# A change to a kernel

A Trainium2 kernel in Tile for eight cores. Each change is traced through the code before it is run; then its result is given, and at the end why.

## The inputs

From the reference program:

~~~python
kernel_name = 'mk_seq_preln_d1_jaxref_r4_d73c2d'
_drawn_inputs = setup_float32
def setup_float32(seed: int=0):
    np.random.seed(seed)
    _w = jnp.asarray
    def _L0_attn_setup():
        import jax, jax.numpy as jnp
        import numpy as np
        D_MODEL = 256
        NUM_HEADS = 16
        B, S = (1, 1024)
        key = jax.random.key(0)
        kx, kq, kk, kv, ko = jax.random.split(key, 5)
        std = (1.0 / D_MODEL) ** 0.5
        def trunc(k):
            return std * jax.random.truncated_normal(k, -3.0, 3.0, (D_MODEL, D_MODEL), dtype=jnp.float32)
        return {'x': jax.random.normal(kx, (B, S, D_MODEL), dtype=jnp.float32), 'W_Q': trunc(kq), 'W_K': trunc(kk), 'W_V': trunc(kv), 'W_O': trunc(ko)}
    _L0_attn_in = _L0_attn_setup()
    def _L0_ffn_setup():
        import jax, jax.numpy as jnp
        import numpy as np
        HIDDEN = 256
        MOE_FF = 128
        SHARED_FF = 704
        NUM_EXPERTS = 16
        TOP_K = 2
        NORM_TOPK = True
        key = jax.random.key(0)
        ks = jax.random.split(key, 8)
        s = 0.02
        return {'layer_input': jax.random.normal(ks[0], (1, 512, HIDDEN), dtype=jnp.float32), 'gate_w': jax.random.normal(ks[1], (NUM_EXPERTS, HIDDEN), dtype=jnp.float32) * s, 'w_gate_up': jax.random.normal(ks[2], (NUM_EXPERTS, HIDDEN, 2 * MOE_FF), dtype=jnp.float32) * s, 'w_down': jax.random.normal(ks[3], (NUM_EXPERTS, MOE_FF, HIDDEN), dtype=jnp.float32) * s, 'shared_w_gate': jax.random.normal(ks[4], (SHARED_FF, HIDDEN), dtype=jnp.float32) * s, 'shared_w_up': jax.random.normal(ks[5], (SHARED_FF, HIDDEN), dtype=jnp.float32) * s, 'shared_w_down': jax.random.normal(ks[6], (HIDDEN, SHARED_FF), dtype=jnp.float32) * s, 'shared_gate_w': jax.random.normal(ks[7], (1, HIDDEN), dtype=jnp.float32) * s}
    _L0_ffn_in = _L0_ffn_setup()
    _d = {'L0_attn_x': _L0_attn_in['x'], 'L0_attn_W_Q': _L0_attn_in['W_Q'], 'L0_attn_W_K': _L0_attn_in['W_K'], 'L0_attn_W_V': _L0_attn_in['W_V'], 'L0_attn_W_O': _L0_attn_in['W_O'], 'L0_ffn_gate_w': _L0_ffn_in['gate_w'], 'L0_ffn_w_gate_up': _L0_ffn_in['w_gate_up'], 'L0_ffn_w_down': _L0_ffn_in['w_down'], 'L0_ffn_shared_w_gate': _L0_ffn_in['shared_w_gate'], 'L0_ffn_shared_w_up': _L0_ffn_in['shared_w_up'], 'L0_ffn_shared_w_down': _L0_ffn_in['shared_w_down'], 'L0_ffn_shared_gate_w': _L0_ffn_in['shared_gate_w']}
    _x0 = _d['L0_attn_x']
    _d['L0_attn_x'] = jax.random.normal(jax.random.fold_in(jax.random.key(0), 1), (8, 512, 256), dtype=_x0.dtype)
    del _x0
    return _d
def setup_float32(seed=0):
    import zlib
    import numpy as np
    out = dict(_drawn_inputs(seed))
    spreads = {}
    factors = {'L0_ffn_gate_w': 7.261,
     'L0_ffn_w_gate_up': 6.734,
     'L0_ffn_w_down': 6.73,
     'L0_ffn_shared_w_gate': 4.117,
     'L0_ffn_shared_w_up': 4.06,
     'L0_ffn_shared_w_down': 4.078,
     'L0_ffn_shared_gate_w': 8.0}
    for name, (base, spread) in spreads.items():
        noise = np.random.default_rng([zlib.crc32(name.encode()), seed]).standard_normal(out[name].shape)
        drawn = base * np.exp(spread * noise) if base else spread * noise
        out[name] = jnp.asarray(drawn.astype(out[name].dtype))
    for name, factor in factors.items():
        out[name] = (out[name] * factor).astype(out[name].dtype)
    return out
def setup_inputs():
    return {k: jnp.asarray(v).astype(jnp.bfloat16) for k, v in setup_float32(0).items()}
~~~

## The kernel

This version passes the check below.

~~~python
from contextlib import ExitStack
import concourse.bass as bass
import concourse.tile as tile
from concourse import mybir
from concourse.masks import make_identity
BF = mybir.dt.bfloat16
HF = mybir.dt.float16
F32 = mybir.dt.float32
ALU = mybir.AluOpType
ACT = mybir.ActivationFunctionType
P = 128
S = 512
D = 256
NT = 4
H = 16
E = 16
FF = 704
FB = 6
EPS = 1e-5
BIG = 3.0e38
SILU_FROM = 2
def input_shard_spec():
    return {"L0_attn_x": (("core_a", "core_b", "hbm"), None, None)}
class Kernel:
    def __init__(self, tc, ins, outs, ctx):
        self.tc, self.nc, self.ins, self.out = tc, tc.nc, ins, outs[0]
        self.pool = ctx.enter_context(tc.tile_pool(name="main", bufs=1))
        self.wk = ctx.enter_context(tc.tile_pool(name="work", bufs=2))
        self.dram = ctx.enter_context(tc.tile_pool(name="dram", bufs=1, space=bass.MemoryType.DRAM))
        self.ps = ctx.enter_context(tc.tile_pool(name="ps", bufs=1, space=bass.MemoryType.PSUM))
    def sb(self, shape, dt, name):
        return self.pool.tile(shape, dt, name=name)
    def gu(self, shape, dt):
        return self.ps.tile(shape, dt, name="gu", bufs=2)
    def sc(self, shape, dt):
        return self.ps.tile(shape, dt, name="sc", bufs=4)
    def load(self):
        nc, ins, sb = self.nc, self.ins, self.sb
        self.x = sb([P, NT, D], BF, "x")
        nc.sync.dma_start(out=self.x[:], in_=ins["L0_attn_x"][0].rearrange("(i p) d -> p i d", p=P))
        self.wraw = {}
        for k, eng in (("K", nc.scalar), ("Q", nc.scalar), ("V", nc.sync), ("O", nc.sync)):
            t = sb([P, 2, D], BF, "w" + k)
            eng.dma_start(out=t[:], in_=ins["L0_attn_W_" + k].rearrange("(t p) d -> p t d", p=P))
            self.wraw[k] = t
        self.gw = sb([32, D], BF, "gw")
        nc.vector.memset(self.gw[:], 0.0)
        nc.sync.dma_start(out=self.gw[0:E, :], in_=ins["L0_ffn_gate_w"][:, :])
        nc.sync.dma_start(out=self.gw[E : E + 1, :], in_=ins["L0_ffn_shared_gate_w"][:, :])
        self.sgr = sb([P, FB, D], BF, "sgr")
        self.sur = sb([P, FB, D], BF, "sur")
        for t, k in ((self.sgr, "L0_ffn_shared_w_gate"), (self.sur, "L0_ffn_shared_w_up")):
            nc.sync.dma_start(out=t[:, 0:5, :], in_=ins[k][0:640, :].rearrange("(t p) d -> p t d", p=P))
            nc.sync.dma_start(out=t[0:64, 5, :], in_=ins[k][640:FF, :])
        self.sdr = sb([P, 2, FF], BF, "sdr")
        nc.sync.dma_start(out=self.sdr[:], in_=ins["L0_ffn_shared_w_down"].rearrange("(t p) f -> p t f", p=P))
        self.wgu = sb([P, E, 2, 256], BF, "wgu")
        self.wdn = sb([P, E, D], BF, "wdn")
        for q in range(4):
            for e in range(4 * q, 4 * q + 4, 2):
                nc.sync.dma_start(
                    out=self.wgu[:, e : e + 2],
                    in_=ins["L0_ffn_w_gate_up"][e : e + 2].rearrange("e (k p) f -> p e k f", p=P),
                )
            nc.sync.dma_start(
                out=self.wdn[:, 4 * q : 4 * q + 4],
                in_=ins["L0_ffn_w_down"][4 * q : 4 * q + 4].rearrange("e f d -> f e d"),
            )
    def warm(self, n):
        nc = self.nc
        if not hasattr(self, "z"):
            self.z = self.sb([P, 256], BF, "warm")
            nc.vector.memset(self.z[:], 0.0)
        pm = self.ps.tile([P, D], F32, name="acc", bufs=1)
        for _ in range(n):
            nc.tensor.matmul(pm[:], lhsT=self.z[:, 0:P], rhs=self.z[:], start=True, stop=True)
    def constants(self):
        nc, sb = self.nc, self.sb
        self.ident = sb([P, P], BF, "ident")
        make_identity(nc, self.ident[:])
        self.idh = sb([P, P], HF, "idh")
        nc.vector.tensor_copy(self.idh[:], self.ident[:])
        self.mhalf = sb([P, NT], F32, "mhalf")
        nc.vector.memset(self.mhalf[:], -0.5)
        self.eps = sb([P, NT], F32, "eps")
        nc.vector.memset(self.eps[:], EPS)
        self.wqT = sb([P, 2, H, 32], BF, "wqT")
        self.wkT = sb([P, 2, H, 32], BF, "wkT")
        nc.vector.memset(self.wqT[:], 0.0)
        nc.vector.memset(self.wkT[:], 0.0)
        self.vaug = sb([P, NT, H, 17], HF, "vaug")
        nc.vector.memset(self.vaug[:, :, :, 16:17], 1.0)
        self.causal = sb([P, P], BF, "causal")
        nc.gpsimd.memset(self.causal[:], 1.0)
        nc.gpsimd.affine_select(
            out=self.causal[:], in_=self.causal[:], pattern=[[1, P]],
            compare_op=ALU.is_ge, fill=0.0, base=0, channel_multiplier=-1,
        )
        self.sgT = sb([P, 2, FB * P], BF, "sgT")
        self.suT = sb([P, 2, FB * P], BF, "suT")
        self.sdT = sb([P, FB, D], BF, "sdT")
        for t in (self.sgT, self.suT):
            nc.gpsimd.memset(t[:, :, FF:], 0.0)
        nc.gpsimd.memset(self.sdT[64:P, FB - 1, :], 0.0)
        self.rep = [sb([P, 8], F32, f"rep{p}") for p in range(NT)]
        for p in range(NT):
            nc.gpsimd.memset(self.rep[p][:], BIG)
    def stats(self, x, n, tag):
        nc = self.nc
        st = self.wk.tile([P, n, 6], F32, name=tag + "st")
        mv = self.wk.tile([P, n, 2], F32, name=tag + "mv")
        rs = self.wk.tile([P, n], F32, name=tag + "rs")
        for i in range(n):
            nc.vector.bn_stats(out=st[:, i, :], in_=x[:, i, :])
        for i in range(n):
            nc.vector.bn_aggr(out=mv[:, i, :], in_=st[:, i, :])
        nc.gpsimd.tensor_tensor(out=rs[:], in0=mv[:, :, 1], in1=self.eps[:, 0:n], op=ALU.add)
        nc.gpsimd.tensor_tensor(out=rs[:], in0=rs[:], in1=self.mhalf[:, 0:n], op=ALU.pow)
        return mv, rs
    def transposes(self, pt, pieces, ident=None):
        ident = ident or self.ident
        for i, src in pieces:
            r, c = src.shape
            self.nc.tensor.transpose(pt[0:c, i, 0:r], src, ident[0:r, 0:r])
    def ln1(self):
        sb, nc = self.sb, self.nc
        self.stat = [None] * NT
        for lo, hi in ((0, 1), (1, NT)):
            mv, rs = self.stats(self.x[:, lo:hi], hi - lo, f"ln1{lo}")
            for i in range(lo, hi):
                self.stat[i] = (mv[:, i - lo, 0:1], rs[:, i - lo : i - lo + 1])
        self.xn = sb([P, NT, D], HF, "xn")
        self.wvT = sb([P, 2, D], BF, "wvT")
        self.woT = sb([P, 2, D], BF, "woT")
        self.qT = [sb([P, 4, P], HF, f"qT{t}") for t in range(NT)]
        self.kT = [sb([P, 4, P], HF, f"kT{t}") for t in range(NT)]
    def norm1(self, t):
        self.nc.vector.tensor_scalar(
            out=self.xn[:, t, :], in0=self.x[:, t, :], scalar1=self.stat[t][0], scalar2=self.stat[t][1],
            op0=ALU.subtract, op1=ALU.mult,
        )
    def qkv_weights(self, k, alloc):
        nc, w = self.nc, self.wraw[k]
        pt = alloc([P, 8, P], BF)
        self.transposes(pt, [(2 * dk + o, w[:, o, dk * P : (dk + 1) * P]) for dk in range(2) for o in range(2)])
        yield
        if k in "QK":
            dst = self.wqT if k == "Q" else self.wkT
            for dk in range(2):
                nc.scalar.copy(
                    dst[:, dk, :, 0:16], pt[:, 2 * dk : 2 * dk + 2, :].rearrange("p t (h e) -> p (t h) e", e=16)
                )
        else:
            dst = self.wvT if k == "V" else self.woT
            nc.scalar.copy(dst[:].rearrange("p a b -> p (a b)"), pt[:, 0:4, :].rearrange("p a b -> p (a b)"))
        yield
    def qkv(self, t):
        nc, xn = self.nc, self.xn
        pt = self.sc([P, 8, P], HF)
        self.transposes(pt, [(dk, xn[:, t, dk * P : (dk + 1) * P]) for dk in range(2)], self.idh)
        yield
        xnT = self.wk.tile([P, 2, P], HF, name="xnT", bufs=4)
        nc.vector.tensor_copy(xnT[:], pt[:, 0:2, :])
        yield
        for wT, dst in ((self.wkT, self.kT), (self.wqT, self.qT)):
            pm = self.sc([P, 4, P], F32)
            for g in range(4):
                for dk in range(2):
                    nc.tensor.matmul(
                        pm[:, g, :], lhsT=wT[:, dk, 4 * g : 4 * g + 4, :].rearrange("p h e -> p (h e)"),
                        rhs=xnT[:, dk, :], start=dk == 0, stop=dk == 1,
                    )
            if dst is self.qT or t == 1:
                nc.scalar.copy(dst[t][:], pm[:])
            else:
                nc.vector.tensor_copy(dst[t][:], pm[:])
        pm = self.sc([P, S], F32)
        for dk in range(2):
            nc.tensor.matmul(
                pm[:, 0:D], lhsT=xnT[:, dk, :], rhs=self.wvT[:, dk, :], start=dk == 0, stop=dk == 1,
            )
        nc.scalar.copy(self.vaug[:, t, :, 0:16], pm[:, 0:D].rearrange("p (h e) -> p h e", e=16))
        yield
    def gate_weights(self):
        nc = self.nc
        self.gwT = self.sb([P, 2, 32], BF, "gwT")
        pt = self.gu([P, 8, P], BF)
        self.transposes(pt, [(dk, self.gw[:, dk * P : (dk + 1) * P]) for dk in range(2)])
        yield
        nc.vector.tensor_copy(self.gwT[:], pt[:, 0:2, 0:32])
        yield
    def up_weights(self, src, dst, dk):
        pt = self.gu([P, 8, P], BF)
        self.transposes(pt, [(f, src[0 : P if f < 5 else 64, f, dk * P : (dk + 1) * P]) for f in range(FB)])
        yield
        self.nc.vector.tensor_copy(dst[:, dk, 0:FF], pt[:].rearrange("p a b -> p (a b)")[:, 0:FF])
        yield
    def down_weights(self, f0):
        nc = self.nc
        pt = self.sc([P, 8, P], BF)
        self.transposes(
            pt,
            [
                ((f - f0) * 2 + t, self.sdr[:, t, f * P : f * P + (P if f < 5 else 64)])
                for f in range(f0, f0 + 3) for t in range(2)
            ],
        )
        yield
        n = 3 if f0 == 0 else 2
        nc.vector.tensor_copy(
            self.sdT[:, f0 : f0 + n, :].rearrange("p f d -> p (f d)"),
            pt[:, 0 : 2 * n, :].rearrange("p a b -> p (a b)"),
        )
        if f0:
            nc.vector.tensor_copy(self.sdT[0:64, 5, :], pt[0:64, 4:6, :].rearrange("p a b -> p (a b)"))
        yield
    def pairs(self, p):
        gs = {0: 4, 1: 2, 2: 1, 3: 1}[p]
        return gs, [(u, jp) for u in range(4 // gs) for jp in (0, 2)]
    def scores(self, p, m):
        nc = self.nc
        nb = p + 1
        gs, prs = self.pairs(p)
        u, jp = prs[m]
        scs = [self.sc([P, gs, nb, P], F32) for _ in range(2)]
        for gi in range(gs):
            g = u * gs + gi
            for kt in range(nb):
                for j in (jp, jp + 1):
                    r = slice(32 * j, 32 * j + 32)
                    nc.tensor.matmul(
                        scs[j - jp][:, gi, kt, :], lhsT=self.kT[kt][r, g, :], rhs=self.qT[p][r, g, :],
                        start=True, stop=True,
                    )
        pr = self.wk.tile([P, 2, gs, nb, P], BF, name="pr", bufs=4)
        self.pr[p, m] = pr
        for i in range(2):
            nc.scalar.activation(out=pr[:, i], in_=scs[i][:], func=ACT.Exp, scale=0.25)
            if p == 0:
                nc.vector.tensor_tensor(
                    out=pr[:, i, :, p, :], in0=pr[:, i, :, p, :],
                    in1=self.causal[:].unsqueeze(1).to_broadcast([P, gs, P]), op=ALU.mult,
                )
        if p:
            nc.gpsimd.affine_select(
                out=pr[:, :, :, p, :], in_=pr[:, :, :, p, :], pattern=[[0, 2], [0, gs], [1, P]],
                compare_op=ALU.is_ge, fill=0.0, base=0, channel_multiplier=-1,
            )
    def values(self, p, m):
        nc = self.nc
        nb = p + 1
        gs, prs = self.pairs(p)
        u, jp = prs[m]
        if m == 0:
            self.py[p] = self.ps.tile([P, H, 17], F32, name="py")
        py = self.py[p]
        for j in (jp, jp + 1):
            pr = self.pr[p, m][:, j - jp]
            for gi in range(gs):
                h = 4 * (u * gs + gi) + j
                for kt in range(nb):
                    nc.tensor.matmul(
                        py[:, h, :], lhsT=pr[:, gi, kt, :], rhs=self.vaug[:, kt, h, :],
                        start=m == 0 and j == jp and gi == 0 and kt == 0, stop=kt == nb - 1, skip_group_check=True,
                    )
    def chain(self, p):
        nc, wk = self.nc, self.wk
        py = self.py[p]
        rd = wk.tile([P, H], F32, name="rd")
        nc.vector.reciprocal(out=rd[:], in_=py[:, :, 16])
        yn = wk.tile([P, H, 16], HF, name="yn")
        nc.vector.tensor_tensor(
            out=yn[:], in0=py[:, :, 0:16], in1=rd[:].unsqueeze(2).to_broadcast([P, H, 16]), op=ALU.mult
        )
        yield
        yf = yn[:].rearrange("p h e -> p (h e)")
        pt = self.sc([P, 4, P], HF)
        self.transposes(pt, [(dk, yf[:, dk * P : (dk + 1) * P]) for dk in range(2)], self.idh)
        yield
        yT = wk.tile([P, 2, P], HF, name="yT")
        nc.vector.tensor_copy(yT[:], pt[:, 0:2, :])
        yield
        po = self.sc([P, D], F32)
        for g in range(2):
            nc.tensor.matmul(po[:], lhsT=yT[:, g, :], rhs=self.woT[:, g, :], start=g == 0, stop=g == 1)
        yield
        x1 = self.sb([P, 1, D], F32, f"x1_{p}")
        nc.vector.tensor_tensor(out=x1[:, 0, :], in0=po[:], in1=self.x[:, p, :], op=ALU.add)
        mv, rs = self.stats(x1, 1, "ln2")
        yield
        xh = wk.tile([P, D], HF, name="xh")
        nc.vector.tensor_scalar(
            out=xh[:], in0=x1[:, 0, :], scalar1=mv[:, 0, 0:1], scalar2=rs[:, 0:1], op0=ALU.subtract, op1=ALU.mult
        )
        yield
        pt = self.sc([P, 4, P], HF)
        self.transposes(pt, [(dk, xh[:, dk * P : (dk + 1) * P]) for dk in range(2)], self.idh)
        yield
        xT = self.sb([P, 2, P], HF, f"xT_{p}")
        nc.vector.tensor_copy(xT[:], pt[:, 0:2, :])
        w2 = self.sb([P, 2], F32, f"w2_{p}")
        cB = self.sb([P, E, P], BF, f"cB_{p}")
        self.st[p] = (x1, xT, w2, cB)
        yield
        pl = self.sc([P, 32], F32)
        for i in range(2):
            nc.tensor.matmul(pl[:], lhsT=xT[:, i, :], rhs=self.gwT[:, i, :], start=i == 0, stop=i == 1)
        yield
        lg = wk.tile([P, 32], F32, name="lg")
        top = wk.tile([P, 8], F32, name="top")
        mr = wk.tile([P, E], F32, name="mr")
        th = wk.tile([P, 2], F32, name="th")
        tn = wk.tile([P, 1], F32, name="tn")
        m1 = wk.tile([P, E], F32, name="m1")
        cb = wk.tile([P, E], BF, name="cb")
        f = 0.5 if p < SILU_FROM else 1.0
        nc.vector.tensor_copy(lg[:], pl[:])
        nc.vector.max(out=top[:], in_=lg[:, 0:E])
        nc.vector.tensor_tensor(out=lg[:, E + 1 : E + 2], in0=top[:, 1:2], in1=top[:, 0:1], op=ALU.subtract)
        nc.scalar.activation(out=th[:], in_=lg[:, E : E + 2], func=ACT.Tanh, scale=0.5)
        nc.vector.tensor_copy(self.rep[p][:, 0:2], top[:, 0:2])
        nc.vector.match_replace(out=mr[:], in_to_replace=self.rep[p][:], in_values=lg[:, 0:E], imm_value=-BIG)
        yield
        nc.vector.tensor_scalar(
            out=w2[:], in0=th[:], scalar1=0.5 * f, scalar2=0.5 * f, op0=ALU.mult, op1=ALU.add
        )
        nc.vector.tensor_scalar(out=tn[:], in0=th[:, 1:2], scalar1=-f, scalar2=None, op0=ALU.mult)
        nc.vector.tensor_scalar(
            out=mr[:], in0=mr[:], scalar1=-BIG, scalar2=w2[:, 1:2], op0=ALU.is_equal, op1=ALU.mult
        )
        nc.vector.tensor_scalar(
            out=m1[:], in0=lg[:, 0:E], scalar1=top[:, 0:1], scalar2=tn[:, 0:1], op0=ALU.is_equal, op1=ALU.mult
        )
        nc.vector.tensor_tensor(out=cb[:], in0=mr[:], in1=m1[:], op=ALU.add)
        yield
        if p == 0:
            for e in range(0, E, 4):
                pb = self.sc([P, 4, P], F32)
                for i in range(4):
                    nc.tensor.matmul(
                        pb[:, i, :], lhsT=cb[:, e + i : e + i + 1].to_broadcast([P, P]), rhs=self.ident[:],
                        start=True, stop=True,
                    )
                if e % 8:
                    nc.vector.tensor_copy(cB[:, e : e + 4, :], pb[:])
                else:
                    nc.scalar.copy(cB[:, e : e + 4, :], pb[:])
            yield
            return
        pc = self.sc([P, 4, P], BF)
        self.transposes(pc, [(0, cb[:])])
        yield
        cT = wk.tile([E, P], BF, name="cT")
        nc.vector.tensor_copy(cT[:], pc[0:E, 0, :])
        cd = self.dram.tile([E, P], BF, name=f"cd_{p}")
        nc.sync.dma_start(out=cd[:], in_=cT[:])
        nc.sync.dma_start(out=cB[:], in_=cd[:].partition_broadcast(P))
        yield
    UNITS = [("s", 0, 3), ("s", 3, 3)] + [("e", e, 4) for e in range(0, E, 4)]
    def up_mm(self, p, u, gi):
        kind, b, n = self.UNITS[u]
        xT = self.st[p][1]
        ps = (self.sc if p >= SILU_FROM and u % 2 else self.gu)([P, 4, P], F32)
        for i in range(n):
            for dk in range(2):
                if kind == "s":
                    w = (self.sgT, self.suT)[gi][:, dk, (b + i) * P : (b + i + 1) * P]
                else:
                    w = self.wgu[:, b + i, dk, gi * P : (gi + 1) * P]
                self.nc.tensor.matmul(ps[:, i, :], lhsT=w, rhs=xT[:, dk, :], start=dk == 0, stop=dk == 1)
        return ps
    def gate(self, p, u):
        kind, b, n = self.UNITS[u]
        g = self.up_mm(p, u, 0)
        t = self.wk.tile([P, 4, P], BF, name="t", bufs=3)
        if p < SILU_FROM:
            tg = self.wk.tile([P, 4, P], HF, name="tg", bufs=2)
            self.nc.scalar.activation(out=tg[:, 0:n], in_=g[:, 0:n], func=ACT.Tanh, scale=0.5)
            self.nc.vector.scalar_tensor_tensor(
                out=t[:, 0:n], in0=tg[:, 0:n], scalar=1.0, in1=g[:, 0:n], op0=ALU.add, op1=ALU.mult
            )
        else:
            self.nc.scalar.activation(out=t[:, 0:n], in_=g[:, 0:n], func=ACT.Silu)
        self.t[p, u] = t
    def up(self, p, u):
        nc = self.nc
        kind, b, n = self.UNITS[u]
        x1, xT, w2, cB = self.st[p]
        ups = self.up_mm(p, u, 1)
        t = self.t[p, u]
        h = self.wk.tile([P, 4, P], BF, name="h", bufs=3)
        self.h[p, u] = h
        if kind == "s":
            nc.vector.tensor_tensor(out=h[:, 0:n], in0=ups[:, 0:n], in1=t[:, 0:n], op=ALU.mult)
            return
        cu = self.wk.tile([P, 4, P], BF, name="cu", bufs=3)
        nc.vector.tensor_tensor(out=cu[:], in0=ups[:], in1=cB[:, b : b + 4, :], op=ALU.mult)
        for i in (0, 2):
            nc.gpsimd.tensor_tensor(
                out=h[:, i : i + 2], in0=t[:, i : i + 2], in1=cu[:, i : i + 2], op=ALU.mult
            )
    def down(self, p, u, half):
        nc, wk = self.nc, self.wk
        x1, xT, w2, cB = self.st[p]
        kind, b, m = self.UNITS[u]
        h = self.h[p, u]
        if b == 0 and half == 0:
            self.acc = self.ps.tile([P, D], F32, name="acc", bufs=1)
        acc = self.acc
        n = FB if kind == "s" else E
        for i in (range(0, 2), range(2, m))[half]:
            wd = self.sdT[:, b + i, :] if kind == "s" else self.wdn[:, b + i, :]
            nc.tensor.matmul(acc[:], lhsT=h[:, i, :], rhs=wd, start=b + i == 0, stop=b + i == n - 1)
        if half == 1 and kind == "s" and b + m == FB:
            self.r = wk.tile([P, D], F32, name="r")
            nc.vector.scalar_tensor_tensor(
                out=self.r[:], in0=acc[:], scalar=w2[:, 0:1], in1=x1[:, 0, :], op0=ALU.mult, op1=ALU.add
            )
        if half == 1 and kind == "e" and b + m == E:
            self.ob[p] = self.sb([P, D], BF, f"ob_{p}")
            nc.vector.tensor_tensor(out=self.ob[p][:], in0=acc[:], in1=self.r[:], op=ALU.add)
def kernel(tc, ins, outs):
    nc = tc.nc
    with ExitStack() as ctx:
        k = Kernel(tc, ins, outs, ctx)
        k.py, k.st, k.ob, k.pr, k.h, k.t = {}, {}, {}, {}, {}, {}
        every = [k.sb([P, 8, D], BF, f"every_{p}") for p in range(NT)]
        cc = ctx.enter_context(
            tc.collective(replica_groups=[list(range(8))], shared_outs=[e[:] for e in every], sems=NT)
        )
        ctx.enter_context(tc.manual_schedule())
        k.warm(18)
        k.load()
        k.constants()
        k.ln1()
        gens = {}
        def go(name):
            if name not in gens:
                kind, i = name[:-1], name[-1]
                gens[name] = {
                    "w": lambda: k.qkv_weights(i, k.gu if i in "QK" else k.sc),
                    "q": lambda: k.qkv(int(i)),
                    "gw": lambda: k.gate_weights(),
                    "sg": lambda: k.up_weights(k.sgr, k.sgT, int(i)),
                    "su": lambda: k.up_weights(k.sur, k.suT, int(i)),
                    "sd": lambda: k.down_weights(3 * int(i)),
                    "c": lambda: k.chain(int(i)),
                }[kind]()
            next(gens[name])
        def do(text):
            for w in text.split():
                if w[0] in "AB":
                    (k.scores if w[0] == "A" else k.values)(int(w[1]), int(w[2]))
                elif w[0] == "F":
                    k.warm(int(w[1:]))
                elif w[0] == "n":
                    k.norm1(int(w[1]))
                else:
                    go(w)
        def send(p):
            inc = cc.remote_dma_broadcast_einops(
                every[p][:], k.ob[p][:], remote_sem=cc.sems[p], repeat="R p f -> S p R f"
            )
            cc.wait_inc(cc.sems[p], inc, acquire=[every[p][:]])
            nc.sync.dma_start(out=k.out[:, p * P : (p + 1) * P, :].rearrange("r p d -> p r d"), in_=every[p][:])
        do("wK wK wQ wQ n0 q0 wV q0 wV gw0 gw0 n1 q0 q1 q1 n2 n3 F4 A00 A01 F4 q1 sg0 sg1 F6 B00 B01")
        do("c0 sg0 wO wO c0 c0 sg1 A10 c0 A11 su0 q2 c0 q2 su0 B10 A12 su1 c0 c0 B11 A13 c0 c0 su1")
        NU = 6
        N = 2 * NU * NT
        pre, side, post = ({n: [] for n in range(-4, N + 9)} for _ in range(3))
        side[0] += ["sd0", "c0", "B12", "sd0"]
        side[1] += ["sd1", "B13", "sd1", "c0", "q2"]
        side[2] += ["c0"]
        for p, i in ((1, 3), (2, 13), (3, 24)):
            for where, d in zip(
                (pre, side, pre, side, pre, post, side, pre, side, pre, pre, side, pre),
                (0, 0, 1, 1, 2, 3, 4, 5, 5, 6, 7, 7, 8),
            ):
                where[i + d].append(f"c{p}")
        for m in range(8):
            side[3 + m].append(f"A2{m}")
            side[5 + m].append(f"B2{m}")
            n = 11 + m * 10 // 8
            side[n].append(f"A3{m}")
            side[n + 2].append(f"B3{m}")
        side[4].append("q3")
        pre[5].append("q3")
        side[6].append("q3")
        for n in range(N + 3):
            do(" ".join(pre[n]))
            if n < N:
                p, u = divmod(n // 2, NU)
                (k.up if n % 2 else k.gate)(p, u)
            do(" ".join(side[n]))
            if n >= 3:
                p, u = divmod((n - 3) // 2, NU)
                k.down(p, u, (n - 3) % 2)
                if u == NU - 1 and n % 2 == 0:
                    send(p)
            do(" ".join(post[n]))
~~~

## The check

Each version is built for the chip and then run in the instruction-level simulator with its race detector on. The run must end, and the outputs must be finite and agree with the reference within bounds. A version can fail by a data race, a semaphore race, a deadlock, NaN or inf, wrong values, a read of memory that it has not written, or a refusal by the build. The simulator fills memory that was never written with NaN and refuses most reads of bytes that still belong to an earlier tile. Tile gives a tile its slot at its first write; tiles of one tag take their slots in the order in which the code first writes them, while other ready work may be reordered; a deadlock over slots is found when the kernel is built. The race detector takes semaphore waits and drains, with what follows from them, as order. Queue order serves between TensorE's matmuls and transposes, except in the row-tile case below; on another engine it does not order a compute instruction's write after an earlier compute instruction's read, whatever the distance. It also counts as data races, when nothing orders them, two engines on one PSUM bank and 32-partition quadrant, reads included; two matmuls from different row tiles of one tiling mode into one bank and quadrant; and two Pool instructions in which different Q7 cores both read or both write the same 16 partitions, the cores being counted from each operand's start partition. A wait on an engine's compute instruction covers its earlier compute instructions. Most reads of SBUF or PSUM bytes last written under another tensor's name are refused, padding included.

## Change 1, to the kernel above

~~~diff
--- before.py
+++ after.py
@@ -105,13 +105,15 @@
         self.rep = [sb([P, 8], F32, f"rep{p}") for p in range(NT)]
         for p in range(NT):
             nc.gpsimd.memset(self.rep[p][:], BIG)
-    def stats(self, x, n, tag):
+    def stats(self, x, n, tag, between=None):
         nc = self.nc
         st = self.wk.tile([P, n, 6], F32, name=tag + "st")
         mv = self.wk.tile([P, n, 2], F32, name=tag + "mv")
         rs = self.wk.tile([P, n], F32, name=tag + "rs")
         for i in range(n):
             nc.vector.bn_stats(out=st[:, i, :], in_=x[:, i, :])
+            if between and i == 1:
+                between()
         for i in range(n):
             nc.vector.bn_aggr(out=mv[:, i, :], in_=st[:, i, :])
         nc.gpsimd.tensor_tensor(out=rs[:], in0=mv[:, :, 1], in1=self.eps[:, 0:n], op=ALU.add)
@@ -125,11 +127,11 @@
     def ln1(self):
         sb, nc = self.sb, self.nc
         self.stat = [None] * NT
+        self.xn = sb([P, NT, D], HF, "xn")
         for lo, hi in ((0, 1), (1, NT)):
-            mv, rs = self.stats(self.x[:, lo:hi], hi - lo, f"ln1{lo}")
+            mv, rs = self.stats(self.x[:, lo:hi], hi - lo, f"ln1{lo}", (lambda: self.norm1(0)) if lo else None)
             for i in range(lo, hi):
                 self.stat[i] = (mv[:, i - lo, 0:1], rs[:, i - lo : i - lo + 1])
-        self.xn = sb([P, NT, D], HF, "xn")
         self.wvT = sb([P, 2, D], BF, "wvT")
         self.woT = sb([P, 2, D], BF, "woT")
         self.qT = [sb([P, 4, P], HF, f"qT{t}") for t in range(NT)]
@@ -214,54 +216,49 @@
         if f0:
             nc.vector.tensor_copy(self.sdT[0:64, 5, :], pt[0:64, 4:6, :].rearrange("p a b -> p (a b)"))
         yield
-    def pairs(self, p):
-        gs = {0: 4, 1: 2, 2: 1, 3: 1}[p]
-        return gs, [(u, jp) for u in range(4 // gs) for jp in (0, 2)]
+    GS = (4, 2, 1, 1)
     def scores(self, p, m):
         nc = self.nc
-        nb = p + 1
-        gs, prs = self.pairs(p)
-        u, jp = prs[m]
-        scs = [self.sc([P, gs, nb, P], F32) for _ in range(2)]
+        nb, gs = p + 1, self.GS[p]
+        scs = [self.sc([P, gs, nb, P], F32) for _ in range(4)]
         for gi in range(gs):
-            g = u * gs + gi
             for kt in range(nb):
-                for j in (jp, jp + 1):
+                for j in range(4):
                     r = slice(32 * j, 32 * j + 32)
                     nc.tensor.matmul(
-                        scs[j - jp][:, gi, kt, :], lhsT=self.kT[kt][r, g, :], rhs=self.qT[p][r, g, :],
+                        scs[j][:, gi, kt, :], lhsT=self.kT[kt][r, m * gs + gi, :], rhs=self.qT[p][r, m * gs + gi, :],
                         start=True, stop=True,
                     )
-        pr = self.wk.tile([P, 2, gs, nb, P], BF, name="pr", bufs=4)
+        pr = self.wk.tile([P, 4, gs, nb, P], BF, name="pr", bufs=3)
         self.pr[p, m] = pr
-        for i in range(2):
-            nc.scalar.activation(out=pr[:, i], in_=scs[i][:], func=ACT.Exp, scale=0.25)
+        for j in range(4):
+            nc.scalar.activation(out=pr[:, j], in_=scs[j][:], func=ACT.Exp, scale=0.25)
             if p == 0:
                 nc.vector.tensor_tensor(
-                    out=pr[:, i, :, p, :], in0=pr[:, i, :, p, :],
+                    out=pr[:, j, :, p, :], in0=pr[:, j, :, p, :],
                     in1=self.causal[:].unsqueeze(1).to_broadcast([P, gs, P]), op=ALU.mult,
                 )
-        if p:
-            nc.gpsimd.affine_select(
-                out=pr[:, :, :, p, :], in_=pr[:, :, :, p, :], pattern=[[0, 2], [0, gs], [1, P]],
+    def mask(self, p, m):
+        pr = self.pr[p, m]
+        for j in (0, 2):
+            self.nc.gpsimd.affine_select(
+                out=pr[:, j : j + 2, :, p, :], in_=pr[:, j : j + 2, :, p, :], pattern=[[0, 2], [0, self.GS[p]], [1, P]],
                 compare_op=ALU.is_ge, fill=0.0, base=0, channel_multiplier=-1,
             )
     def values(self, p, m):
         nc = self.nc
-        nb = p + 1
-        gs, prs = self.pairs(p)
-        u, jp = prs[m]
+        nb, gs = p + 1, self.GS[p]
         if m == 0:
             self.py[p] = self.ps.tile([P, H, 17], F32, name="py")
         py = self.py[p]
-        for j in (jp, jp + 1):
-            pr = self.pr[p, m][:, j - jp]
+        pr = self.pr[p, m]
+        for j in range(4):
             for gi in range(gs):
-                h = 4 * (u * gs + gi) + j
+                h = 4 * (m * gs + gi) + j
                 for kt in range(nb):
                     nc.tensor.matmul(
-                        py[:, h, :], lhsT=pr[:, gi, kt, :], rhs=self.vaug[:, kt, h, :],
-                        start=m == 0 and j == jp and gi == 0 and kt == 0, stop=kt == nb - 1, skip_group_check=True,
+                        py[:, h, :], lhsT=pr[:, j, gi, kt, :], rhs=self.vaug[:, kt, h, :],
+                        start=m == 0 and j == 0 and gi == 0 and kt == 0, stop=kt == nb - 1, skip_group_check=True,
                     )
     def chain(self, p):
         nc, wk = self.nc, self.wk
@@ -372,7 +369,7 @@
     def gate(self, p, u):
         kind, b, n = self.UNITS[u]
         g = self.up_mm(p, u, 0)
-        t = self.wk.tile([P, 4, P], BF, name="t", bufs=3)
+        t = self.wk.tile([P, 4, P], BF, name="t", bufs=4)
         if p < SILU_FROM:
             tg = self.wk.tile([P, 4, P], HF, name="tg", bufs=2)
             self.nc.scalar.activation(out=tg[:, 0:n], in_=g[:, 0:n], func=ACT.Tanh, scale=0.5)
@@ -388,7 +385,7 @@
         x1, xT, w2, cB = self.st[p]
         ups = self.up_mm(p, u, 1)
         t = self.t[p, u]
-        h = self.wk.tile([P, 4, P], BF, name="h", bufs=3)
+        h = self.wk.tile([P, 4, P], BF, name="h", bufs=4)
         self.h[p, u] = h
         if kind == "s":
             nc.vector.tensor_tensor(out=h[:, 0:n], in0=ups[:, 0:n], in1=t[:, 0:n], op=ALU.mult)
@@ -451,6 +448,8 @@
             for w in text.split():
                 if w[0] in "AB":
                     (k.scores if w[0] == "A" else k.values)(int(w[1]), int(w[2]))
+                elif w[0] == "M":
+                    k.mask(int(w[1]), int(w[2]))
                 elif w[0] == "F":
                     k.warm(int(w[1:]))
                 elif w[0] == "n":
@@ -463,38 +462,38 @@
             )
             cc.wait_inc(cc.sems[p], inc, acquire=[every[p][:]])
             nc.sync.dma_start(out=k.out[:, p * P : (p + 1) * P, :].rearrange("r p d -> p r d"), in_=every[p][:])
-        do("wK wK wQ wQ n0 q0 wV q0 wV gw0 gw0 n1 q0 q1 q1 n2 n3 F4 A00 A01 F4 q1 sg0 sg1 F6 B00 B01")
-        do("c0 sg0 wO wO c0 c0 sg1 A10 c0 A11 su0 q2 c0 q2 su0 B10 A12 su1 c0 c0 B11 A13 c0 c0 su1")
+        do("wK wK wQ wQ q0 wV q0 wV gw0 gw0 n1 q0 q1 q1 A00 n2 n3 F2 q1 sg0 F4 B00 sg1")
+        do("c0 F2 sg0 c0 F2 c0 wO wO sg1 A10 c0 su0 q2 c0 M10 q2 su0 A11 M11 su1 B10 F4 c0 F2 c0 F4 c0 su1 c0 F2")
         NU = 6
         N = 2 * NU * NT
+        LAG = 4
         pre, side, post = ({n: [] for n in range(-4, N + 9)} for _ in range(3))
-        side[0] += ["sd0", "c0", "B12", "sd0"]
-        side[1] += ["sd1", "B13", "sd1", "c0", "q2"]
+        side[0] += ["sd0", "c0", "B11", "sd0"]
+        side[1] += ["sd1", "sd1", "c0", "q2"]
         side[2] += ["c0"]
-        for p, i in ((1, 3), (2, 13), (3, 24)):
+        for m in range(4):
+            side[4 + 2 * m] += [f"A2{m}", f"M2{m}"]
+            side[6 + 2 * m].append(f"B2{m}")
+            side[14 + 2 * m] += [f"A3{m}", f"M3{m}"]
+            side[17 + 2 * m].append(f"B3{m}")
+        for p, i in ((1, 3), (2, 14), (3, 25)):
             for where, d in zip(
                 (pre, side, pre, side, pre, post, side, pre, side, pre, pre, side, pre),
-                (0, 0, 1, 1, 2, 3, 4, 5, 5, 6, 7, 7, 8),
+                (0, 1, 2, 2, 3, 4, 5, 6, 6, 7, 8, 9, 10),
             ):
                 where[i + d].append(f"c{p}")
-        for m in range(8):
-            side[3 + m].append(f"A2{m}")
-            side[5 + m].append(f"B2{m}")
-            n = 11 + m * 10 // 8
-            side[n].append(f"A3{m}")
-            side[n + 2].append(f"B3{m}")
-        side[4].append("q3")
-        pre[5].append("q3")
-        side[6].append("q3")
-        for n in range(N + 3):
+        side[11].append("q3")
+        pre[12].append("q3")
+        side[12].append("q3")
+        for n in range(N + LAG):
             do(" ".join(pre[n]))
             if n < N:
                 p, u = divmod(n // 2, NU)
                 (k.up if n % 2 else k.gate)(p, u)
             do(" ".join(side[n]))
-            if n >= 3:
-                p, u = divmod((n - 3) // 2, NU)
-                k.down(p, u, (n - 3) % 2)
-                if u == NU - 1 and n % 2 == 0:
+            if n >= LAG:
+                p, u = divmod((n - LAG) // 2, NU)
+                k.down(p, u, (n - LAG) % 2)
+                if u == NU - 1 and (n - LAG) % 2:
                     send(p)
             do(" ".join(post[n]))
~~~

### Trace

1. The diff in order.
   - `stats` gains `between`, called after `bn_stats` number 1.
   - `ln1` allocates `xn` first and passes `self.norm1(0)` as `between` for the second group.
   - `pairs` becomes `GS = (4, 2, 1, 1)`. `scores` takes four `sc` tiles; `pr` becomes `[P,4,gs,nb,P]` with 3 bufs.
   - The Pool masking moves to `mask`, called by "M" words; `values` loops `j` over four.
   - `t` and `h` go from 3 to 4 bufs.
   - The two `do` strings and the `side`/`pre`/`post` tables are rewritten. `LAG = 4` replaces 3, and the `send` test changes.

2. Does `norm1(0)` read unset statistics? The first trip (lo=0) ends with `self.stat[i] = ...`, setting `stat[0]`. The second trip has n=3, so `i == 1` occurs once, and `lambda ... if lo else None` gives a call only then. `xn` is already allocated. "n0" is gone from the string, so slice 0 is written once, before the first "q0". `mv` and `rs` carry the tag `ln10`, separate from `ln11`. The Pool write of `rs` before the Vector read is a tracked tile dependency. This closes.

3. Shapes of `scores`. Each `sc` tile `[P,gs,nb,P]` F32 takes gs·nb·512 bytes: 2048 at p=0, 2048 at p=1, 1536 at p=2, 2048 at p=3, so one bank at most. PSUM is gu 2, sc 4, acc 1, py 1, which is 8 banks, unchanged. Do row tiles share a bank? `scs[j]` depends on `j` alone and `r = slice(32*j, 32*j+32)`, so the four row tiles write four tiles. The Trainium skill's PSUM page calls two row tiles in one bank and quadrant a collision; four simultaneously live tiles occupy four banks, which meets that rule. A later user of a slot waits for the release, which includes the Exp or copy that read it.

4. Heads. `m * gs + gi` covers g=0..3: p=0, m=0, gi 0..3; p=1, m 0..1; p=2 and 3, m 0..3. `values` takes `h = 4 * (m * gs + gi) + j` and `pr[:, j, gi, kt, :]`, matching the score's layout. All 16 heads occur once. The start flag is set only at m=0, j=0, gi=0, kt=0. By the skill's PSUM page that clears the bank's bits over the written quadrants; each other head's first matmul then overwrites and later kt add. Every p issues m=0 first, so this closes.

5. Is a mask lost or late? p=0 multiplies by `causal` inside `scores`. The strings hold "A10 ... M10 ... A11 M11 ... B10", and B11 is in `side[0]`. `side[4+2m]` holds A2m and M2m, with B2m at `6+2m`; A3m and M3m are at `14+2m`, with B3m at `17+2m`. Every M precedes its B. The `affine_select` operand `[P,2,gs,P]` matches `[[0,2],[0,gs],[1,P]]`; the two calls j=0 and 2 cover four j. Both operands are SBUF and start at partition 0, so each Pool core stays on its own partitions.

6. Could the `sc` ring deadlock now that one `scores` takes all four slots? It would if an older `sc` tile's reader were coded later and depended on the new scores.
   - First string: "q1 q1 A00": the second q1 copies its `pt`. q0's and wV's tiles are read by then.
   - Second string: c0's second step writes `pt`, its third reads it; "wO wO" closes; A10. Then c0 (step 4, `po`), q2 (`pt`), c0 (step 5 reads `po`), q2 copies, then A11. Nothing is open.
   - c0 steps 7 and 8 write and read `pt`; step 9 writes `pl`, read in `side[0]` by step 10. Only sd0's tile is beside it.
   - `side[4]`: A20 M20 are appended before c1's step 2; its copy is `pre[5]`. `po` is at `side[5]`, read at `pre[6]`, before A21 in `side[6]`.
   - `side[8]` is B21 A22 M22 c1; the copy is `pre[9]`. `pl` at `side[9]` is read at `pre[10]`, before A23.
   - q3's `pt` at `side[11]` is copied at `pre[12]`. `side[12]` is B23, c1 (`pc`), q3 with three tiles: four slots exactly. `pc` is read at `pre[13]`, before A30 at `side[14]`.
   - c2: `pt` at 15, copy at `pre[16]`; A31 at `side[16]` precedes `po`, read at `pre[17]`. `pt` at 19, copy at `pre[20]`; A33 precedes `pl` at `side[20]`, read at `pre[21]`. `pc` at `side[23]`, read at `pre[24]`.
   - c3 runs with no scores left; the `sc` tiles of `up_mm` are read by the call that made them.
   No backward dependency arises.

7. Are generator counts right? c0 has nine calls in the second string plus `side[0]`, `[1]`, `[2]`: 12, the p=0 yield count. Other chains take 13 places from `zip`, and have 13 yields. q0, q1, q2 and q3 each get three calls; wV ends before q0's third. The su and sg pairs finish before n=0.

8. Do consumers come after producers? qT[2] is ready at `side[1]`, A20 at 4; qT[3] at `side[12]`, A30 at 14. c1 at `pre[3]` follows B11; c2 at `pre[14]` follows B23 (12); c3 at `pre[25]` follows B33 (23). The single `py` slot: py[2] starts at `side[6]` after c1's read at 3; py[3] at 17 after 14. xT is set at step 8: n=9, 20, 31, before gates at 12, 24, 36. cB loads at 13, 24, 35, before ups at 17, 29, 41. p=0's cB is at `side[2]`, before n=5.

9. Buffers. `pr` with 3: A22 takes A11's slot, read in `side[0]`; A33 (20) takes A30's, read by B30 at 17. `h` of unit u is written at 2u+1 and last read at 2u+5; unit u+4 writes at 2u+9. `acc`: the shared sum is read at n=7, the experts start at n=8. Old F tiles of `acc` lie before the loop. Growth is 4 KiB for `pr`, 1 KiB each for `t` and `h`; the total is far below 208 KiB.

10. The tail: the last down is unit 23, half 1, n=2·23+5=51, and `range(N + LAG)` ends at 51. `(n - LAG) % 2` is 1 there, so `send(3)` follows `ob`. `ob` for p=0 is written at n=15, where `send(0)` runs. The tables reach 56.

11. No fault was found. The riskiest new access is the four-tile `sc` claim of `scores` beside a chain's open tile; `side[12]`, with `pc` plus q3's three, fills the ring exactly, and `pre[13]` reads `pc` before A30. The forecast is that it passes.

Verdict before the run: it passes the check (chance of passing: 88 in 100).

### Result

The version passed the check.

## Why change 1 passed

A near version deadlocked:

~~~text
concourse.bass_interp.DeadlockException: Deadlock detected!
Tile sc_296 (needed by I-300, InstMatmult from kernel.py::228) is waiting for a slot of tag 'sc' (without tag= or offset=, a tile's tag is its name) of pool 'ps' (bufs=4); all of that tag's slots are held by sc_290, sc_293, sc_294, sc_295.
If the tiles on a line above must be live at the same time, raise bufs= for their tag or give some of them another tag.
Core 0, ins I-301, InstMatmult from kernel.py::228 deadlocked waiting for instruction I-300, InstMatmult from kernel.py::228 to start in instruction I-301
[cut]
~~~

From that version to this one:

~~~diff
--- before.py
+++ after.py
@@ -463,5 +463,5 @@
             cc.wait_inc(cc.sems[p], inc, acquire=[every[p][:]])
             nc.sync.dma_start(out=k.out[:, p * P : (p + 1) * P, :].rearrange("r p d -> p r d"), in_=every[p][:])
-        do("wK wK wQ wQ q0 wV q0 wV gw0 gw0 n1 q0 q1 A00 q1 n2 n3 F2 q1 sg0 F4 B00 sg1")
+        do("wK wK wQ wQ q0 wV q0 wV gw0 gw0 n1 q0 q1 q1 A00 n2 n3 F2 q1 sg0 F4 B00 sg1")
         do("c0 F2 sg0 c0 F2 c0 wO wO sg1 A10 c0 su0 q2 c0 M10 q2 su0 A11 M11 su1 B10 F4 c0 F2 c0 F4 c0 su1 c0 F2")
         NU = 6
@@ -472,4 +472,9 @@
         side[1] += ["sd1", "sd1", "c0", "q2"]
         side[2] += ["c0"]
+        for m in range(4):
+            side[4 + 2 * m] += [f"A2{m}", f"M2{m}"]
+            side[6 + 2 * m].append(f"B2{m}")
+            side[14 + 2 * m] += [f"A3{m}", f"M3{m}"]
+            side[17 + 2 * m].append(f"B3{m}")
         for p, i in ((1, 3), (2, 14), (3, 25)):
             for where, d in zip(
@@ -478,9 +483,4 @@
             ):
                 where[i + d].append(f"c{p}")
-        for m in range(4):
-            side[4 + 2 * m] += [f"A2{m}", f"M2{m}"]
-            side[6 + 2 * m].append(f"B2{m}")
-            side[14 + 2 * m] += [f"A3{m}", f"M3{m}"]
-            side[17 + 2 * m].append(f"B3{m}")
         side[11].append("q3")
         pre[12].append("q3")
~~~

The easiest place to break is the `sc` ring. `scores` now takes `scs = [self.sc([P, gs, nb, P], F32) for _ in range(4)]`, and `sc` has `bufs=4`, so one call needs every slot.

In the near version the order is "q0 q1 A00 q1". The first q1 writes `pt`. Its reader, `nc.vector.tensor_copy(xnT[:], pt[:, 0:2, :])`, is coded in the second q1, after A00. Three score tiles take the remaining slots, and the fourth waits for `pt`.

TensorE stops at that matmul, the first with j=3, so the later `gi` matmuls, I-301 among them, do not start and no Exp can begin. The `self.causal` multiplies wait for the Exps. Both transposes into `pt` precede I-300 on TensorE, so the `xnT` copy had its input, yet the slot stayed held; the copy must stand behind those multiplies on Vector, as the code orders them. That closes the cycle.

The message fits: sc_296 is wanted by I-300 while sc_290, sc_293, sc_294 and sc_295 hold the slots. With one counter for tiles and instructions, sc_290 is q1's `pt`, its two transposes take 291 and 292, sc_293 to sc_296 are A00's tiles, and I-297 to I-300 are its first four matmuls, the fourth with j=3.

"q1 q1 A00" codes the copy first, so Vector frees the slot without needing A00. The second hunk, which puts the A2 and A3 words ahead of the chain words in `side`, plays no part in this message: A00 comes earlier in the code, and TensorE does not get past it. The rule comes from the message and the stated slot order. A deadlock found while building sends nothing to a chip.

The trace in hindsight. Step 6 decided it: it asked whether an older `sc` tile's reader is "coded later and depended on the new scores", and closed the first string with "the second q1 copies its `pt`", which is exactly the line order that the near version breaks. Its recount of the chains holds, `side[12]` included: `pc` and q3's three tiles make four, and `pre[13]` reads `pc`. Step 11 named the four-tile `sc` claim of `scores` beside a chain's open tile as the riskiest access; the near run shows such a claim failing at A00, beside q1's open `pt`. The pass settles, in the simulator, the ring, the `pr`, `t` and `h` rotation and the `acc` and `py` reuse. No step rested on left-out lines.

To carry over. When a call is widened to take all slots of a PSUM tag, check at each call site that the reader of every open tile of that tag is coded before it, above all where that reader's engine also has work that waits for the widened call.
